# A change to a kernel

A Trainium2 kernel in raw Bass. Each change is traced through the code before it is run; then its result is given, and at the end why.

## The inputs

The reference program's inputs, by name, type and shape:

~~~text
x: float32 [6250, 128]
src: int32 [200000]
dst: int32 [200000]
edge_attr_64: float32 [200000, 64]
L0_gnn_W_e: float32 [64, 128]
L0_gnn_b_e: float32 [128]
L0_gnn_eps: float32 [1]
L0_gnn_W1: float32 [128, 256]
L0_gnn_b1: float32 [256]
L0_gnn_gamma: float32 [256]
L0_gnn_beta: float32 [256]
L0_gnn_W2: float32 [256, 128]
L0_gnn_b2: float32 [128]
L1_gnn_W0: float32 [128, 128]
L1_gnn_b0: float32 [128]
L1_gnn_W1: float32 [128, 128]
L1_gnn_b1: float32 [128]
L1_gnn_W2: float32 [128, 128]
L1_gnn_b2: float32 [128]
~~~

## The kernel

This version passes the check below. Parts that the changes do not touch are left out, as marked.

~~~python
from contextlib import ExitStack
import concourse.bass as bass
from concourse import mybir
F32 = mybir.dt.float32
F32R = mybir.dt.float32r
BF16 = mybir.dt.bfloat16
F16 = mybir.dt.float16
U8 = mybir.dt.uint8
U16 = mybir.dt.uint16
I32 = mybir.dt.int32
ALU = mybir.AluOpType
ACT = mybir.ActivationFunctionType
AX_X = mybir.AxisListType.X
P = 128
J = 8
GE = P * J
W = 72
R = 4
D = 20
DP = D // 4
HP = 4
HQ = HP // 2
ROWP = HP + 2
XB = 5
RB = 24
LB = 4
RE = 2
RING = 5
BEHIND = 2
ENDS = "DAPDADAPDADAP"
# ... lines 31 to 34 left out
PC = 7
CB = 25
BY_DVE = 4
WIDE = 2
# ... lines 39 to 44 left out
DIAG_AT = 16
# ... lines 46 to 49 left out
def build(nc, E, x_flat, x_rows, x_cols, src_slots, src_chunks, dst_rows, dst_slots, dst_chunks, edge_cols, we_rows, be_row, par_cols,
          w1_rows, w2_rows, wg_rows, b2_row, out):
    N, F = out.shape
    FE = edge_cols.shape[1] // 2
    H = w1_rows.shape[1]
    NT = cdiv(N, P)
    NP = NT * P
    NL = N - (NT - 1) * P
# ... lines 58 to 64 left out
    CH = G * J
    NCHK = cdiv(E, P)
    HC = NT * DP
    HB = NT * D
    NBLK = cdiv(N, D)
    LOOPS = NBLK * D
    NPR = cdiv(E, 2 * P)
    PIECES = NT // PC
    NCB = cdiv(NBLK, CB)
    LASTC = N - CB * D * (NCB - 1)
    NB = cdiv(N, 512)
    NB4 = cdiv(NT, 4)
# ... lines 77 to 80 left out
    x1s = nc.dram_tensor("x1_spill", (NP, F), F32)
# ... lines 82 to 84 left out
    with ExitStack() as ctx:
        def sb(name, shape, dt=F32):
            return ctx.enter_context(nc.sbuf_tensor(name, shape, dt))
        def sem(name):
            return ctx.enter_context(nc.semaphore(name))
        def here():
            return cdiv(nc.sbuf_base, 32) * 32
        ones = sb("ones", [P, P])
        ones_b = sb("ones_b", [P, P], BF16)
        ident = sb("ident", [P, P])
# ... lines 95 to 97 left out
        tiny = sb("tiny", [P, 1])
# ... lines 99 to 101 left out
        be = sb("be", [P, 2, F])
# ... lines 103 to 110 left out
        flag = sb("flag", [P, 4])
        sums = sb("sums", [1, 1])
        flag_i = sb("flag_i", [1, 2], I32)
# ... lines 114 to 116 left out
        stats = sb("stats", [P, NT, 6])
        stat2 = sb("stat2", [P, 2, NB, 6])
        mv = sb("mv", [P, NT, 2])
        rstd = sb("rstd", [P, NT])
        shift = sb("shift", [P, NT])
# ... lines 122 to 140 left out
        scale = sb("scale", [P, CH])
# ... lines 142 to 145 left out
        dead_end = nc.sbuf_base
        acc_at = here()
        acc = sb("acc", [P, 2, NA])
        z_at = here()
        z = sb("z", [P, 2, NP])
        hT = z[:, 0, :]
        dinv_r = acc[:, 1, 0:NP]
# ... lines 153 to 158 stand in the diff
        dst_c = zf[:, 3072:3072 + CH].bitcast(I32)
        src_c = zf[:, 4640:4640 + CH].bitcast(I32)
# ... lines 161 to 181 left out
        rowt_at = cdiv(wide_at + WIDE * PC * CB * D * 4, 32) * 32
        halves_at = rowt_at + 2 * 2 * 2048
        halves = nc.alloc_sbuf_tensor_at("halves", [P, 2, NT, F], F32R, offset=halves_at)
        rowt = nc.alloc_sbuf_tensor_at("rowt", [P, 2, 512], F32, offset=rowt_at)
        cut = nc.alloc_sbuf_tensor_at("cut", [P, 2, 512], F32, offset=rowt_at + 4096)
        wide = nc.alloc_sbuf_tensor_at("wide", [P, WIDE, PC, CB * D], F32R, offset=wide_at)
# ... lines 188 to 193 stand in the diff
        psS = ctx.enter_context(nc.psum_tensor("psS", [P, 512], F32))
        psT0 = psA[:, 4, :]
        psE = [psE0, psA[:, 0:2, :].rearrange("p b (a e) -> p (b a) e", e=P)]
        psT = [psT0, psA[:, 2, :]]
        ring = psA[:, :, :].rearrange("p b n -> p (b n)")
        win = psS[:, 0:2 * W].rearrange("p (a w) -> p a w", a=2)
# ... lines 200 to 214 left out
        step = sem("step")
# ... lines 216 to 250 left out
        o_ok = sem("o_ok")
        x1_ok = sem("x1_ok")
        x1_out = sem("x1_out")
        x1_back = sem("x1_back")
# ... lines 255 to 263 left out
        var_ok = sem("var_ok")
        dev_ok = sem("dev_ok")
# ... lines 266 to 269 left out
        over_ok = sem("over_ok")
        over_mm = sem("over_mm")
        flag_ok = sem("flag_ok")
        a_in = [sem(f"a_in{k}") for k in range(2)]
        looped = sem("looped")
        wide_ve = sem("wide_ve")
        wide_act = sem("wide_act")
# ... lines 277 to 281 left out
        d_taken = sem("d_taken")
        d_split = sem("d_split")
        d_out = sem("d_out")
        d_h = sem("d_h")
        f_mm = sem("f_mm")
        f_ok = sem("f_ok")
        fa_ok = sem("fa_ok")
# ... lines 289 to 294 stand in the diff
        SPE = [mybir.EngineType.SP]
        ACTE = [mybir.EngineType.Activation]
        PEE = [mybir.EngineType.PE]
# ... lines 298 to 307 left out
        def either(eng, engines, k, general_path):
            eng.wait_ge(flag_ok, k + 1)
            general = number(engines, flag_i[0:1, k:k + 1], 0, 1)
# ... lines 311 to 313 left out
                apart(eng)
        def size(g):
# ... lines 316 to 321 stand in the diff
            return sum(not alone(k) for k in range(q + 1))
        def ready_after(c):
            return min((PC * c + PC - 1) // 4 + 1, NB4 - 1)
        def blocks_in(b):
            return min(CB, NBLK - CB * b)
        def widen(q, b, t0, t1):
            nb = blocks_in(b)
            to = wide[:, q % WIDE, t0:t1, 0:nb * D].rearrange("p a (k d) -> p a k d", d=D // 2)
            c = q % PIECES
            fro = of_sources(b_slot(q), 0, nb, PC * c + t0, PC * c + t1).rearrange("p k (a d) -> p a k d", d=D // 2)
            return to, fro
        def of_sources(slot, k0, k1, t0, t1):
# ... lines 334 to 339 stand in the diff
            sp.dma_start(eaT[:, g % RE, :, :], edge_cols[g, :, :, :]).then_inc(ea_in[g % RE], 16)
        sem_s = {n: sem("s_" + n) for n in ("idx", "dst", "rel", "zero", "cols", "agg0", "stage", "ea", "rows", "prod",
                                              "sum", "msg", "relk", "hot", "mm", "done")}
        sem_g = {n: sem("g_" + n) for n in ("idx", "dst", "rel", "turn0", "h0", "hw", "row", "table", "self", "acc0", "stage", "rows",
                                              "relk", "hot", "mm", "done", "scaled", "h")}
# ... lines 345 to 357 left out
            act.wait_ge(sems["done"], at * KW + g * KW + 1)
# ... lines 359 to 366 left out
        def edge_columns(pe, slot, n):
            for half in range(2):
                pe.matmul(psE0[0:n, 4 * half:4 * half + 4, :].rearrange("p j f -> p (j f)"), ones_b[:, 0:n],
                          edge_bias[:, :, :].rearrange("p j f -> p (j f)"), start=True, stop=True)
                for q in range(2 * half, 2 * half + 2):
                    mm = pe.matmul(psE0[0:n, 2 * q:2 * q + 2, :].rearrange("p j f -> p (j f)"), eaT[:, slot, q, 0:n], we[:, :],
                                   start=False, stop=True, skip_group_check=True)
            return mm
        def general_window_mm(pe, sems, at, g, n, degrees):
            with pe.Fori(0, KW) as k:
                pe.wait_ge(sems["hot"], at * KW + g * KW + k + 1)
                pe.wait_ge(sems["done"], at * KW + g * KW + k + 1)
                for j in range(J):
                    mm = pe.matmul(psS[:, 0:W], g_rows[0:n, j, :], onehot[0:n, 0, j, :], start=(j == 0), stop=(j == J - 1))
                if degrees:
                    high = onehot[0:n, 0, :, :].bitcast(BF16).rearrange("p j (w h) -> p j w h", h=2)
                    for j in range(J):
                        mm = pe.matmul(psS[:, W:2 * W], ones_b[0:n, :], high[:, j, :, 1], start=(j == 0), stop=(j == J - 1))
                mm.then_inc(sems["mm"], 1)
# ... lines 386 to 394 left out
                ve.wait_ge(sems["mm"], at * KW + g * KW + k + 1)
# ... lines 396 to 399 left out
                ve.tensor_tensor(to, part, to, ALU.add).then_inc(sems["done"], 1)
# ... lines 401 to 405 left out
                sp.wait_ge(sem_s["done"], g * KW + 1)
# ... lines 407 to 409 left out
            sp.wait_ge(sem_s["done"], G * KW + 1)
# ... lines 411 to 426 left out
            pe.wait_ge(sem_s["done"], G * KW + 1)
        def general_sum_ve(ve):
# ... lines 429 to 433 left out
            ve.tensor_scalar(acc[:, 0, 0:NP], acc[:, 0, 0:NP], one_eps[:, 0:1], None, ALU.mult).then_inc(sem_s["agg0"], 1)
# ... lines 435 to 437 left out
            ve.engine_nop().then_inc(sem_s["done"], 1)
            ve.engine_nop().then_inc(sem_s["relk"], 1)
            def body(g, n):
# ... lines 441 to 443 left out
                ve.wait_ge(sem_s["done"], g * KW + 1)
                general_window_add(ve, sem_s, 0, g, n, True)
            general_groups(ve, body)
# ... lines 447 to 452 stand in the diff
                    sp.wait_ge(sem_g["row"], lay * NB4 + (b + 1))
# ... lines 454 to 463 stand in the diff
                act.wait_ge(sem_g["acc0"], lay * NB + NB)
                general_groups(act, lambda g, n: general_stage(act, sem_g, lay * G, g, n))
                for b in range(NB):
                    n = min(512, NP - 512 * b)
                    act.wait_ge(sem_g["scaled"], lay * NB + (b + 1))
# ... lines 469 to 474 stand in the diff
                n = min(8, NT - 8 * b)
                if b >= 2:
                    pe.wait_ge(sem_g["h0"], b - 1)
                for t in range(n):
                    mm = pe.transpose(psE[b % 2][:, t, :], x1b[:, 8 * b + t, :], ident[:, :])
                mm.then_inc(sem_g["turn0"], 1)
            pe.wait_ge(sem_g["h0"], NB8)
            for lay in range(3):
                if lay > 0:
                    pe.wait_ge(sem_g["h"], lay * NB)
                for b in range(NB4):
# ... lines 486 to 488 left out
                    for t in range(n):
                        mm = pe.matmul(psT[b % 2][:, P * t:P * t + P], hT[:, P * (4 * b + t):P * (4 * b + t) + P],
                                       wg[:, lay, :], start=True, stop=True)
                    mm.then_inc(sem_g["hw"], 1)
                for b in range(NB):
# ... lines 494 to 496 left out
                    mm = pe.matmul(psE[b % 2][:, 0:4, :].rearrange("p a e -> p (a e)")[:, 0:n], wg[:, lay, :],
                                   hT[:, 512 * b:512 * b + n], start=True, stop=True)
                    mm.then_inc(sem_g["self"], 1)
                def body(g, n):
                    pe.wait_ge(sem_g["rows"], 16 * J * (lay * G) + 16 * J * g + 16 * J)
                    apart(pe)
# ... lines 503 to 508 stand in the diff
            ve.tensor_copy(rel[0:TP, GF, :], g_dst[0:TP, GF, :]).then_inc(sem_g["rel"], 1)
            for b in range(NB8):
                n = min(8, NT - 8 * b)
                ve.wait_ge(sem_g["turn0"], b + 1)
                ve.tensor_copy(hT[:, 1024 * b:1024 * b + P * n], psE[b % 2][:, 0:n, :].rearrange("p a e -> p (a e)")
                               ).then_inc(sem_g["h0"], 1)
            ve.wait_ge(sem_g["rel"], 2)
            ve.engine_nop().then_inc(sem_g["done"], 1)
            ve.engine_nop().then_inc(sem_g["relk"], 1)
            for lay in range(3):
# ... lines 519 to 526 left out
                for b in range(NB):
                    n = min(512, NP - 512 * b)
                    ve.wait_ge(sem_g["self"], lay * NB + (b + 1))
                    ve.tensor_tensor(acc[:, 0, 512 * b:512 * b + n], psE[b % 2][:, 0:4, :].rearrange("p a e -> p (a e)")[:, 0:n],
                                     dinv_r[:, 512 * b:512 * b + n], ALU.mult).then_inc(sem_g["acc0"], 1)
# ... lines 532 to 534 left out
                ve.wait_ge(sem_g["done"], (lay + 1) * G * KW + 1)
                for b in range(NB):
                    n = min(512, NP - 512 * b)
# ... lines 538 to 543 stand in the diff
            sp.dma_start(idx[:, :, :], src_slots[:, :, :]).then_inc(idx_in, 16)
            for g in range(RE):
# ... lines 546 to 561 left out
            for s in range(G + 1):
                if s + RE < G:
                    load_ea(sp, s + RE)
                if s >= 1:
                    at = numbers(SPE, tab[2:3, HQ * (s - 1):HQ * s], 0, NBLK + 6)
# ... lines 567 to 576 left out
            for lay in range(3):
                for b in range(NCB):
# ... lines 579 to 581 left out
                    elif lay == 0 and b == 1:
                        for r in range(NB4):
                            n = min(4, NT - 4 * r)
                            sp.wait_ge(x1_ok, r + 1)
                            sp.dma_start(x1s[4 * r * P:(4 * r + n) * P, :].rearrange("(t p) f -> p t f", p=P),
                                         xn[:, 4 * r:4 * r + n, :]).then_inc(x1_out, 16)
                        sp.wait_ge(o_mm, NB4)
                    if q >= 2 * PIECES:
                        sp.wait_ge(wide_ve, shares_ve(q - PIECES - 1))
# ... lines 591 to 609 stand in the diff
                    allow_small_or_imprecise_dtypes=True).then_inc(const_ok, 1)
            gp.iota(iota_r[:, :, 0:2 * HC // ODD], [[2 * HC // ODD, ODD], [1, 2 * HC // ODD]], base=0, channel_multiplier=0,
                    allow_small_or_imprecise_dtypes=True).then_inc(const_ok, 1)
            gp.iota(pid[:, :], [[1, 1]], base=0, channel_multiplier=1,
                    allow_small_or_imprecise_dtypes=True).then_inc(const_ok, 1)
            gp.iota(iota_w[:, :], [[1, W]], base=0, channel_multiplier=0,
# ... lines 616 to 618 left out
            gp.memset(ones[:, :], 1.0).then_inc(const_ok, 1)
            gp.memset(ones_b[:, :], 1.0).then_inc(const_ok, 1)
            gp.memset(tiny[:, :], 1e-5).then_inc(const_ok, 1)
            gp.memset(csum[:, :, :], 0.0).then_inc(const_ok, 1)
            gp.wait_ge(idx_in, 16)
            for g in range(G):
                if g == 2:
                    gp.memset(acc[:, 1, :], 0.0).then_inc(deg0_ok, 1)
                    gp.memset(acc[:, 0, NP:NA], 0.0).then_inc(deg0_ok, 1)
                if g >= R:
                    gp.wait_ge(win_mm, g - R + 1)
                for j in range(J):
                    gp.indirect_dma_start(gath[0:size(g), g % R, j, :], None, x_flat[:, :],
                                          bass.IndirectOffsetOnAxis(ap=idx[0:size(g), g, j:j + 1], axis=0)
                                          ).then_inc(rows_in[g % R], 16)
            either(gp, POOLE, 0, general_sum_pool)
            for b in range(NB4):
                n = min(4, NT - 4 * b)
                gp.wait_ge(ln_inv, b + 1)
# ... lines 638 to 650 stand in the diff
            act.dma_start(be[:, 0, :], be_row.partition_broadcast(P)).then_inc(be_in, 16)
            act.dma_start(we[:, :], we_rows[:, :]).then_inc(we_in, 16)
# ... lines 653 to 677 left out
            def low_hots(s):
                if s >= LB:
                    act.wait_ge(chunk_mm, HQ * (s - LB + 1))
                for q in range(J):
                    ins = act.activation(lows[:, s % LB, q, :], iota_c[:, 0:P], ACT.Abs, bias=low2[:, J * s + q:J * s + q + 1], scale=-1.0)
# ... lines 683 to 689 left out
            for s in range(G):
                at = numbers(ACTE, tab[1:2, HQ * s:HQ * s + HQ], 0, (RING - 1) * 512)
# ... lines 692 to 709 left out
            def rectified_bn(b):
                n = min(512, N - 512 * b)
                for h in range(2):
                    act.activation(z[:, h, 512 * b:512 * b + n], z[:, h, 512 * b:512 * b + n], ACT.Relu,
                                   bias=bn[:, h, 3:4], scale=bn[:, h, 2:3]).then_inc(y_ok, 1)
# ... lines 715 to 719 left out
            for b in range(NB4 + 1):
# ... lines 721 to 724 left out
                if b == 6:
                    act.wait_ge(col_mm, 1)
                    act.activation(dinv_c[:, :], psS[:, 0:NT], ACT.Sqrt, bias=1.0).then_inc(dev_c, 1)
            def root_of_degrees(b):
                n = CB * D if b < NCB - 1 else LASTC
                part = dinv_r[:, CB * D * b:CB * D * b + n]
                act.activation(part, part, ACT.Sqrt, bias=1.0).then_inc(dev_r, 1)
            def widen_act(q, b):
                act.wait_ge(looped, q // PIECES + 1)
# ... lines 734 to 737 left out
                to, fro = widen(q, b, 0 if alone(q) else BY_DVE, PC)
                if q < NCB * PIECES:
# ... lines 740 to 745 stand in the diff
                if b == 0 and lay == 0:
                    act.wait_ge(x1_out, 16 * NB4)
                elif b == 0:
                    act.wait_ge(wide_used2, lay * NCB * PIECES)
                act.activation(halves[:, 0, 4 * b:4 * b + n, :], cut[:, b % 2, 0:P * n].rearrange("p (a e) -> p a e", a=n),
                               ACT.Copy).then_inc(d_high, 1)
            def relu_out(lay, b):
                n = CB * D if b < NCB - 1 else LASTC
                act.wait_ge(d_out, lay * NCB + (b + 1))
                act.activation(hT[:, CB * D * b:CB * D * b + n], rowt[:, b % 2, 0:n], ACT.Relu, bias=bg[:, lay:lay + 1]
                               ).then_inc(d_h, 1)
            for lay in range(3):
# ... lines 758 to 760 left out
                for g in range(NB4):
                    high_half(lay, g)
                    for c in range(PIECES - WIDE):
                        if ready_after(c) == g:
                            widen_act(unit(lay, 0, c + WIDE), 0)
                if lay == 0:
                    root_of_degrees(0)
                for b in range(1, NCB):
                    for c in range(PIECES):
# ... lines 770 to 791 stand in the diff
                pe.wait_ge(ea_in[g % RE], 16 * (g // RE + 1))
                if g >= 1:
                    pe.wait_ge(sum_ok, g)
                edge_columns(pe, g % RE, size(g)).then_inc(edge_mm, 1)
            def window(s):
# ... lines 797 to 801 left out
                if s == FLAG_STEP:
                    pe.wait_ge(bad_ok, 1)
                    pe.transpose(psS[0:1, 2 * P:3 * P], flag[:, 1:2], ident[:, :]).then_inc(over_mm, 1)
# ... lines 805 to 808 left out
            def chunk_pair(p, even_at, odd_at, clear_at):
# ... lines 810 to 818 left out
                for k in (2 * p, 2 * p + 1):
                    for half, at in enumerate((even_at, odd_at)):
                        mm = pe.matmul(ring[:, HC * half:][:, bass.ds(at, HC)], lows[:, (k // J) % LB, k % J, :], hot[:, k % RB, HC * half:HC * half + HC],
# ... lines 822 to 825 left out
            for t in range(2):
                mm = pe.matmul(psS[:, P * t:P * t + P], ones[:, :], diag[:, t, :], start=True, stop=True)
# ... lines 828 to 834 left out
            for s in range(G):
                row = 3 * HP * s
                at = numbers(PEE, tab[0:1, row:row + 3 * HP], 0, (RING - 1) * 512)
# ... lines 838 to 846 left out
            for b in range(NB):
# ... lines 848 to 850 left out
                for h in range(2):
                    mm = pe.matmul(psE[b % 2][:, 4 * h:4 * h + 4, :].rearrange("p a e -> p (a e)")[:, 0:n],
                                   w1[:, P * h:P * h + P], acc[:, 0, 512 * b:512 * b + n], start=True, stop=True)
                mm.then_inc(mlp_mm, 1)
            def second_product(b):
# ... lines 856 to 859 left out
                for t in range(4 * b, 4 * b + n):
                    m = min(P, N - P * t)
                    for h in range(2):
                        mm = pe.matmul(psT[b % 2][0:m, P * (t % 4):P * (t % 4) + P], z[:, h, P * t:P * t + m],
                                       w2[:, h, :], start=(h == 0), stop=(h == 1))
                mm.then_inc(o_mm, 1)
            def turned_rows(b):
# ... lines 867 to 870 left out
                for t in range(n):
                    mm = pe.transpose(psE[b % 2][:, t, :], xn[:, 4 * b + t, :], ident[:, :])
                mm.then_inc(t_mm, 1)
            for b in range(NB4 + 3):
                if b == 4:
                    pe.wait_ge(deg_in, 16)
                    pe.transpose(psS[:, 0:NT], degt[:, :], ident[0:NT, 0:NT]).then_inc(col_mm, 1)
# ... lines 878 to 883 left out
            def rows_times_weights(lay, b):
                n = min(4, NT - 4 * b)
                if lay > 0:
                    pe.wait_ge(d_h, (lay - 1) * NCB + min((512 * b + P * n - 1) // (CB * D), NCB - 1) + 1)
                if b >= 2:
                    pe.wait_ge(d_taken, lay * NB4 + (b - 1))
                for t in range(n):
# ... lines 891 to 896 stand in the diff
                for b in range(NCB):
                    n = CB * D if b < NCB - 1 else LASTC
                    if b >= 2:
# ... lines 900 to 905 stand in the diff
                            if alone(q):
                                if a == 0:
                                    pe.wait_ge(wide_act, q + 1)
                            elif a == 0:
                                pe.wait_ge(wide_ve, shares_ve(q))
                            elif a == BY_DVE:
                                pe.wait_ge(wide_act, q + 1)
                            if b == 0 and t % 4 == 0:
                                if t // 4 + 3 < NB4:
                                    rows_times_weights(lay, t // 4 + 3)
                                pe.wait_ge(d_split, lay * NB4 + (t // 4 + 1))
                                pe.wait_ge(d_high, lay * NB4 + (t // 4 + 1))
                            for half in range(2):
                                mm = pe.matmul(dest[:, 0:n], halves[:, half, t, :], wide[:, q % WIDE, a, 0:n],
                                               start=(t == 0 and half == 0), stop=True,
                                               skip_group_check=not (t == 0 and half == 0))
# ... lines 922 to 941 stand in the diff
            def link(ins):
                ins.then_inc(step, 1)
                steps[0] += 1
                ve.wait_ge(step, steps[0])
            ve.wait_ge(const_ok, N_CONST)
            link(ve.tensor_scalar(ident[:, :], iota_c[:, 0:P], pid[:, 0:1], None, ALU.is_equal))
            ve.tensor_scalar(diagonal[:, :], iota_c[:, 0:DIAG], pid[:, 0:1], float(DIAG_AT), ALU.subtract, ALU.is_equal
# ... lines 949 to 1080 left out
            for s in range(G):
                at = base_of(s)
# ... lines 1083 to 1101 left out
                if s == 8:
                    ve.wait_ge(x_in, 16)
                    ve.wait_ge(par_in, 16 * N_PAR)
                    for t0, t1, m in ((0, NT - 1, P), (NT - 1, NT, NL)):
                        ins = ve.tensor_tensor(xn[0:m, t0:t1, :], xn[0:m, t0:t1, :],
# ... lines 1107 to 1114 left out
            ve.engine_nop().then_inc(flag_ok, 1)
            either(ve, DVEE, 0, general_sum_ve)
            for b in range(NB):
                n = min(512, N - 512 * b)
                ve.wait_ge(z_ok, 2 * (b + 1))
                for h in range(2):
                    ve.bn_stats(stat2[:, h, b, :], z[:, h, 512 * b:512 * b + n]).then_inc(step, 1)
                    steps[0] += 1
            ve.wait_ge(step, steps[0])
            for h in range(2):
                ve.bn_aggr(bn[:, h, 0:2], stat2[:, h, :, :].rearrange("p b s -> p (b s)")).then_inc(bn_ok, 1)
            ve.wait_ge(root_ok, 2)
            for h in range(2):
                link(ve.reciprocal(bn[:, h, 2:3], bn[:, h, 2:3]))
                link(ve.tensor_tensor(bn[:, h, 2:3], bn[:, h, 2:3], cols[:, 2 + h:3 + h], ALU.mult))
# ... lines 1130 to 1153 stand in the diff
                part = xn[0:m, 4 * b:4 * b + n, :]
                ve.wait_ge(o_mm, b + 1)
                ve.tensor_tensor(part, psT[b % 2][0:m, 0:P * n].rearrange("p (a e) -> p a e", a=n), part, ALU.add
                                 ).then_inc(o_ok, 1)
                ve.wait_ge(o_ok, b + 1)
                for t in range(4 * b, 4 * b + n):
                    ve.bn_stats(stats[:, t, :], xn[:, t, :]).then_inc(ln_stat, 1)
                ve.wait_ge(ln_stat, 4 * b + n)
                for t in range(4 * b, 4 * b + n):
                    ins = ve.bn_aggr(mv[:, t, :], stats[:, t, :])
                ins.then_inc(ln_var, 1)
            def inverse(b):
                n = min(4, NT - 4 * b)
                ve.wait_ge(ln_dev, b + 1)
                ve.reciprocal(rstd[:, 4 * b:4 * b + n], rstd[:, 4 * b:4 * b + n]).then_inc(ln_ok, 1)
# ... lines 1169 to 1202 left out
            def add_self_loops(load):
# ... lines 1204 to 1207 left out
                for t in range(lo // P, cdiv(hi, P)):
                    k0, k1 = max(lo, P * t) // D, cdiv(min(hi, P * t + P), D)
                    part = of_sources(load % 2, k0 - CB * b, k1 - CB * b, t, t + 1)
                    at = DIAG_AT + D * k0 - P * t
                    ins = ve.tensor_tensor(part, diagonal[:, at:at + D * (k1 - k0)].rearrange("p (k d) -> p k d", d=D // 2), part, ALU.add)
                ins.then_inc(looped, 1)
            def low_half(lay, b):
# ... lines 1215 to 1217 left out
                if lay > 0 and b == 0:
                    ve.wait_ge(d_h, lay * NCB)
                if lay == 0 and b == 0:
                    ve.wait_ge(x1_out, 16 * NB4)
                ve.tensor_tensor(row.rearrange("p (a e) -> p a e", a=n), psT[b % 2][:, 0:P * n].rearrange("p (a e) -> p a e", a=n),
                                 dinv_c[:, 4 * b:4 * b + n].unsqueeze(2).to_broadcast([P, n, F]), ALU.mult
                                 ).then_inc(d_taken, 1)
                ve.wait_ge(d_taken, lay * NB4 + (b + 1))
# ... lines 1226 to 1230 left out
                if lay > 0 and b == 0:
                    ve.wait_ge(wide_used2, lay * NCB * PIECES)
# ... lines 1233 to 1238 stand in the diff
                    ve.wait_ge(inv_r, b + 1)
                ve.wait_ge(wide_used2, unit(lay, b, PIECES))
                if b >= 2:
                    ve.wait_ge(d_h, lay * NCB + (b - 1))
                ve.tensor_tensor(rowt[:, b % 2, 0:n], psE[b % 2][:, 0:4, :].rearrange("p a e -> p (a e)")[:, 0:n],
                                 dinv_r[:, CB * D * b:CB * D * b + n], ALU.mult).then_inc(d_out, 1)
            for lay in range(3):
# ... lines 1246 to 1251 left out
                ve.wait_ge(d_split, lay * NB4 + NB4)
                add_self_loops(lay * NCB + 1)
                if lay == 0:
                    inverse_root(0)
                for b in range(1, NCB):
                    for c in range(PIECES):
                        widen_ve(unit(lay, b, c), b)
                        if lay == 0 and c == min(4, PIECES - 1):
# ... lines 1260 to 1265 stand in the diff
                    for c in range(WIDE):
                        widen_ve(unit(lay + 1, 0, c), 0)
                scale_out(lay, NCB - 1)
                if lay == 0:
# ... lines 1270 to 1290 stand in the diff
    from concourse.bass_utils import run_bass_kernel_spmd
    nc = bacc.Bacc("TRN2", target_bir_lowering=False, num_devices=1)
# ... lines 1293 to 1296 left out
    groups, tiles = cdiv(e, GE), cdiv(n, P)
# ... lines 1298 to 1324 left out
    build(nc, E=e, out=out, **args)
    ran = run_bass_kernel_spmd(nc, [arrays], core_ids=[0])
    return ran.results[0]["out_0"]
~~~

## The check

Each version is built for the chip and then run in the instruction-level simulator with its race detector on. The run must end, and the outputs must be finite and agree with the reference within bounds. A version can fail by a data race, a semaphore race, a deadlock, NaN or inf, wrong values, a read of memory that it has not written, or a refusal by the build. The simulator fills memory that was never written with NaN and refuses most reads of bytes that still belong to an earlier tile.

## Change 1, to the kernel above

~~~diff
--- before.py
+++ after.py
@@ -153,6 +153,7 @@
         zf = z[:, :, :].rearrange("p a n -> p (a n)")
         gath = work[:, 0:R * J * F].rearrange("p (r j f) -> p r j f", r=R, j=J)
         eaT = work[:, 4096:4096 + RE * HP * P].rearrange("p (r j e) -> p r j e", r=RE, j=HP)
+        onehot_at = here()
         onehot = sb("onehot", [P, 2, J, W])
         held = sb("held", [P, 2, W])
         dst_r = zf[:, 0:4 * ROWP * P].rearrange("p (t c e) -> p t c e", t=2, c=ROWP).bitcast(I32)
@@ -188,6 +189,9 @@
         counts = [nc.alloc_sbuf_tensor_at(f"counts{i}", [P, CB, HB], U8, offset=at)
                   for i, at in enumerate((acc_at, z_at + NP * 4))]
         x1b = z[:, 1, :].rearrange("p (t f) -> p t f", t=NT)
+        ends_at = (onehot_at, onehot_at + 4 * F * 4, halves_at + 2 * NT * F * 4)
+        last_rows = [nc.alloc_sbuf_tensor_at(f"last_rows{i}", [P, 4, F], F32, offset=at) for i, at in enumerate(ends_at)]
+        assert 2 * 4 * F * 4 <= 2 * J * W * 4 and ends_at[2] + 4 * F * 4 <= dead_end
         assert halves_at + 2 * NT * F * 4 <= dead_end and CB * HB <= NP * 4
         psE0 = ctx.enter_context(nc.psum_tensor("psE0", [P, J, P], F32))
         psA = ctx.enter_context(nc.psum_tensor("psA", [P, 5, 512], F32))
@@ -289,6 +293,19 @@
         fp_ok = sem("fp_ok")
         move_ok = sem("move_ok")
         out_in = sem("out_in")
+        g_stat = sem("g_stat")
+        g_mean = sem("g_mean")
+        g_inv = sem("g_inv")
+        e_in = sem("e_in")
+        e_mm = sem("e_mm")
+        e_sum = sem("e_sum")
+        e_stat = sem("e_stat")
+        e_var = sem("e_var")
+        e_dev = sem("e_dev")
+        e_inv = sem("e_inv")
+        e_move = sem("e_move")
+        e_ok = sem("e_ok")
+        e_out = sem("e_out")
         N_CONST = 9
         N_PAR = 4
         POOLE = [mybir.EngineType.Pool]
@@ -316,6 +333,8 @@
             return P if g < GF else TP
         def unit(lay, b, c):
             return (lay * NCB + b) * PIECES + c
+        def tiles_of(b):
+            return [t for t in range(NT) if min((P * t + P - 1) // (CB * D), NCB - 1) == b]
         def alone(q):
             return WIDE <= q % (NCB * PIECES) < PIECES
         def shares_ve(q):
@@ -334,6 +353,14 @@
             return counts[slot][:, k0:k1, :].rearrange("p k (h n) -> p (k h) n", h=2)[:, :, t0 * (D // 2):t1 * (D // 2)]
         def b_slot(q):
             return (q // PIECES) % 2
+        def store_rows(sp, b):
+            tiles = tiles_of(b)
+            sp.wait_ge(e_ok, b + 1)
+            whole = [t for t in tiles if t < NT - 1]
+            sp.dma_start(out[whole[0] * P:(whole[-1] + 1) * P, :].rearrange("(t p) f -> p t f", p=P),
+                         last_rows[b % 3][:, 0:len(whole), :]).then_inc(e_out, 16)
+            if tiles[-1] == NT - 1:
+                sp.dma_start(out[(NT - 1) * P:N, :], last_rows[b % 3][0:NL, len(tiles) - 1, :]).then_inc(e_out, 16)
         def load_ea(sp, g):
             if g >= RE:
                 sp.wait_ge(edge_mm, g - RE + 1)
@@ -447,6 +474,9 @@
             ve.wait_ge(sem_s["done"], G * KW + 1)
         def general_layers_sp(sp):
             general_index_loads(sp, sem_g, True)
+            sp.wait_ge(wide_ve, shares_ve(unit(2, NCB - 1, PIECES - 1)))
+            sp.wait_ge(wide_act, unit(2, NCB - 1, PIECES))
+            sp.dma_start(x1b[:, :, :], x1s[:, :].rearrange("(t p) f -> p t f", p=P)).then_inc(x1_back, 16)
             for lay in range(3):
                 for b in range(NB4):
                     n = min(4, NT - 4 * b)
@@ -454,10 +484,25 @@
                     sp.dma_start(hws[4 * b * P:(4 * b + n) * P, :].rearrange("(t p) f -> p t f", p=P),
                                  xn[:, 4 * b:4 * b + n, :]).then_inc(sem_g["table"], 16)
             sp.wait_ge(sem_g["table"], 48 * NB4)
+            for b in range(NB4):
+                n = min(4, NT - 4 * b)
+                sp.wait_ge({"D": f_ok, "A": fa_ok, "P": fp_ok}[ENDS[b]], ENDS[:b + 1].count(ENDS[b]))
+                if b < NB4 - 1:
+                    sp.dma_start(out[4 * b * P:4 * (b + 1) * P, :].rearrange("(t p) f -> p t f", p=P),
+                                 x1b[:, 4 * b:4 * b + n, :]).then_inc(out_in, 16)
+                else:
+                    sp.dma_start(out[(NT - 1) * P:N, :], x1b[0:NL, NT - 1, :]).then_inc(out_in, 16)
+            sp.wait_ge(out_in, 16 * NB4)
         def general_layers_pool(gp):
             for lay in range(3):
                 gp.wait_ge(sem_g["table"], (lay + 1) * (16 * NB4))
                 general_groups(gp, lambda g, n: general_gather(gp, sem_g, hws[:, :], lay * G, g, n))
+            gp.wait_ge(move_ok, 1)
+            for b in range(NB4):
+                if ENDS[b] == "P":
+                    for t in range(4 * b, min(4 * b + 4, NT)):
+                        ins = gp.tensor_scalar(x1b[:, t, :], x1b[:, t, :], rstd[:, t:t + 1], shift[:, t:t + 1], ALU.mult, ALU.add)
+                    ins.then_inc(fp_ok, 1)
         def general_layers_act(act):
             act.wait_ge(sem_g["idx"], 16)
             for lay in range(3):
@@ -469,6 +514,14 @@
                     act.activation(hT[:, 512 * b:512 * b + n], acc[:, 0, 512 * b:512 * b + n], ACT.Relu,
                                    bias=bg[:, lay:lay + 1]).then_inc(sem_g["h"], 1)
                 act.wait_ge(sem_g["h"], lay * NB + NB)
+            act.wait_ge(var_ok, 1)
+            act.activation(rstd[:, :], mv[:, :, 1], ACT.Sqrt, bias=tiny[:, 0:1]).then_inc(dev_ok, 1)
+            act.wait_ge(move_ok, 1)
+            for b in range(NB4):
+                if ENDS[b] == "A":
+                    for t in range(4 * b, min(4 * b + 4, NT)):
+                        ins = act.activation(x1b[:, t, :], x1b[:, t, :], ACT.Identity, bias=shift[:, t:t + 1], scale=rstd[:, t:t + 1])
+                    ins.then_inc(fa_ok, 1)
         def general_layers_pe(pe):
             pe.wait_ge(x1_back, 16)
             for b in range(NB8):
@@ -503,6 +556,14 @@
                     general_window_mm(pe, sem_g, lay * G, g, n, False)
                 general_groups(pe, body)
             pe.wait_ge(sem_g["h"], 3 * NB)
+            for b in range(NB4):
+                n = min(4, NT - 4 * b)
+                if b >= 2:
+                    pe.wait_ge(o_ok, NB4 + b - 1)
+                for t in range(n):
+                    mm = pe.transpose(psT[b % 2][:, P * t:P * t + P], hT[:, P * (4 * b + t):P * (4 * b + t) + P],
+                                      ident[:, :])
+                mm.then_inc(f_mm, 1)
         def general_layers_ve(ve):
             ve.wait_ge(sem_g["dst"], 16)
             ve.tensor_copy(rel[:, 0:GF, :], g_dst[:, 0:GF, :]).then_inc(sem_g["rel"], 1)
@@ -538,6 +599,29 @@
                     ve.tensor_tensor(acc[:, 0, 512 * b:512 * b + n], acc[:, 0, 512 * b:512 * b + n],
                                      dinv_r[:, 512 * b:512 * b + n], ALU.mult).then_inc(sem_g["scaled"], 1)
                 ve.wait_ge(sem_g["h"], lay * NB + NB)
+            ve.wait_ge(x1_back, 16)
+            for b in range(NB4):
+                n = min(4, NT - 4 * b)
+                ve.wait_ge(f_mm, b + 1)
+                ve.tensor_tensor(x1b[:, 4 * b:4 * b + n, :], psT[b % 2][:, 0:P * n].rearrange("p (a e) -> p a e", a=n),
+                                 x1b[:, 4 * b:4 * b + n, :], ALU.add).then_inc(o_ok, 1)
+            ve.wait_ge(o_ok, 2 * NB4)
+            for t in range(NT):
+                ve.bn_stats(stats[:, t, :], x1b[:, t, :]).then_inc(g_stat, 1)
+            for t in range(NT):
+                ve.wait_ge(g_stat, NT)
+                ve.bn_aggr(mv[:, t, :], stats[:, t, :]).then_inc(g_mean, 1)
+            ve.wait_ge(g_mean, NT)
+            ve.engine_nop().then_inc(var_ok, 1)
+            ve.wait_ge(dev_ok, 1)
+            ve.reciprocal(rstd[:, :], rstd[:, :]).then_inc(g_inv, 1)
+            ve.wait_ge(g_inv, 1)
+            ve.scalar_tensor_tensor(shift[:, :], mv[:, :, 0], -1.0, rstd[:, :], ALU.mult, ALU.mult).then_inc(move_ok, 1)
+            for b in range(NB4):
+                if ENDS[b] == "D":
+                    for t in range(4 * b, min(4 * b + 4, NT)):
+                        ins = ve.tensor_scalar(x1b[:, t, :], x1b[:, t, :], mv[:, t, 0:1], rstd[:, t:t + 1], ALU.subtract, ALU.mult)
+                    ins.then_inc(f_ok, 1)
         block = ctx.enter_context(nc.Block())
         @block.sync
         def _(sp):
@@ -591,19 +675,12 @@
                         sp.wait_ge(wide_act, q - PIECES)
                     nb = blocks_in(b)
                     sp.dma_start(counts[b_slot(q)][:, 0:nb, :], adj[:, CB * b + 2:CB * b + 2 + nb, :]).then_inc(a_in[b_slot(q)], 16)
-            sp.wait_ge(wide_ve, shares_ve(unit(2, NCB - 2, PIECES - 1)))
-            sp.wait_ge(wide_act, unit(2, NCB - 1, 0))
-            sp.dma_start(x1b[:, :, :], x1s[:, :].rearrange("(t p) f -> p t f", p=P)).then_inc(x1_back, 16)
+                    if lay == 2 and b >= 3:
+                        store_rows(sp, b - 3)
+            for b in range(NCB - 3, NCB):
+                store_rows(sp, b)
+            sp.wait_ge(e_out, 16 * (NCB + 1))
             either(sp, SPE, 1, general_layers_sp)
-            for b in range(NB4):
-                n = min(4, NT - 4 * b)
-                sp.wait_ge({"D": f_ok, "A": fa_ok, "P": fp_ok}[ENDS[b]], ENDS[:b + 1].count(ENDS[b]))
-                if b < NB4 - 1:
-                    sp.dma_start(out[4 * b * P:4 * (b + 1) * P, :].rearrange("(t p) f -> p t f", p=P),
-                                 x1b[:, 4 * b:4 * b + n, :]).then_inc(out_in, 16)
-                else:
-                    sp.dma_start(out[(NT - 1) * P:N, :], x1b[0:NL, NT - 1, :]).then_inc(out_in, 16)
-            sp.wait_ge(out_in, 16 * NB4)
         @block.gpsimd
         def _(gp):
             gp.iota(iota_c[:, :], [[1, 2 * HC]], base=0, channel_multiplier=0,
@@ -638,13 +715,25 @@
                 for t in range(4 * b, 4 * b + n):
                     ins = gp.tensor_scalar(xn[:, t, :], xn[:, t, :], rstd[:, t:t + 1], shift[:, t:t + 1], ALU.mult, ALU.add)
                 ins.then_inc(x1_ok, 1)
+            gp.wait_ge(x1_out, 16 * NB4)
+            gp.wait_ge(d_split, 3 * NB4)
+            def load_rows(b):
+                tiles = tiles_of(b)
+                if b >= 3:
+                    gp.wait_ge(e_out, 16 * (b - 2))
+                gp.dma_start(last_rows[b % 3][:, 0:len(tiles), :],
+                             x1s[tiles[0] * P:(tiles[-1] + 1) * P, :].rearrange("(t p) f -> p t f", p=P)).then_inc(e_in, 16)
+            load_rows(0)
+            load_rows(1)
+            for b in range(NCB):
+                if b + 2 < NCB:
+                    load_rows(b + 2)
+                gp.wait_ge(e_inv, b + 1)
+                for i, t in enumerate(tiles_of(b)):
+                    ins = gp.tensor_scalar(last_rows[b % 3][:, i, :], last_rows[b % 3][:, i, :], rstd[:, t:t + 1], shift[:, t:t + 1],
+                                           ALU.mult, ALU.add)
+                ins.then_inc(e_ok, 1)
             either(gp, POOLE, 1, general_layers_pool)
-            gp.wait_ge(move_ok, 1)
-            for b in range(NB4):
-                if ENDS[b] == "P":
-                    for t in range(4 * b, min(4 * b + 4, NT)):
-                        ins = gp.tensor_scalar(x1b[:, t, :], x1b[:, t, :], rstd[:, t:t + 1], shift[:, t:t + 1], ALU.mult, ALU.add)
-                    ins.then_inc(fp_ok, 1)
         @block.scalar
         def _(act):
             act.dma_start(dst_r[:, :, :, :].rearrange("p t c e -> p t (c e)"), dst_rows[:, :, :]).then_inc(dst_in, 16)
@@ -740,6 +829,11 @@
                     act.activation(to, fro, ACT.Copy, accum_out=csum[:, 1, q:q + 1]).then_inc(wide_act, 1)
                 else:
                     act.activation(to, fro, ACT.Copy).then_inc(wide_act, 1)
+            def last_deviation(b):
+                tiles = tiles_of(b)
+                act.wait_ge(e_var, b + 1)
+                act.activation(rstd[:, tiles[0]:tiles[-1] + 1], mv[:, tiles[0]:tiles[-1] + 1, 1], ACT.Sqrt, bias=tiny[:, 0:1]
+                               ).then_inc(e_dev, 1)
             def high_half(lay, b):
                 n = min(4, NT - 4 * b)
                 act.wait_ge(d_cut, lay * NB4 + b + 1)
@@ -770,22 +864,18 @@
                         widen_act(unit(lay, b, c), b)
                         if lay == 0 and c == min(3, PIECES - 1):
                             root_of_degrees(b)
+                        if lay == 2 and b >= 2 and c == 1:
+                            last_deviation(b - 2)
                         if c == min(2, PIECES - 1):
                             relu_out(lay, b - 1)
                 if lay < 2:
                     for c in range(WIDE):
                         widen_act(unit(lay + 1, 0, c), 0)
                 relu_out(lay, NCB - 1)
+            last_deviation(NCB - 2)
+            last_deviation(NCB - 1)
             act.wait_ge(d_h, 3 * NCB)
             either(act, ACTE, 1, general_layers_act)
-            act.wait_ge(var_ok, 1)
-            act.activation(rstd[:, :], mv[:, :, 1], ACT.Sqrt, bias=tiny[:, 0:1]).then_inc(dev_ok, 1)
-            act.wait_ge(move_ok, 1)
-            for b in range(NB4):
-                if ENDS[b] == "A":
-                    for t in range(4 * b, min(4 * b + 4, NT)):
-                        ins = act.activation(x1b[:, t, :], x1b[:, t, :], ACT.Identity, bias=shift[:, t:t + 1], scale=rstd[:, t:t + 1])
-                    ins.then_inc(fa_ok, 1)
         @block.tensor
         def _(pe):
             def edge_product(g):
@@ -891,6 +981,15 @@
                     mm = pe.matmul(psT[b % 2][:, P * t:P * t + P], hT[:, P * (4 * b + t):P * (4 * b + t) + P],
                                    wg[:, lay, :], start=True, stop=True)
                 mm.then_inc(d_hw, 1)
+            def last_turn(b):
+                pe.wait_ge(d_h, 2 * NCB + b + 1)
+                if b == 0:
+                    pe.wait_ge(d_taken, 3 * NB4)
+                if b >= 2:
+                    pe.wait_ge(e_sum, b - 1)
+                for i, t in enumerate(tiles_of(b)):
+                    mm = pe.transpose(psT[b % 2][:, P * i:P * i + P], hT[:, P * t:P * t + P], ident[:, :])
+                mm.then_inc(e_mm, 1)
             for lay in range(3):
                 for b in range(3):
                     rows_times_weights(lay, b)
@@ -900,6 +999,12 @@
                         pe.wait_ge(d_out, lay * NCB + (b - 1))
                     dest = psE[b % 2][:, 0:4, :].rearrange("p a e -> p (a e)")
                     for c in range(PIECES):
+                        if lay == 2 and b == 1 and c == 1:
+                            pe.wait_ge(over_ok, 1)
+                            pe.matmul(psS[:, 0:1], ones[:, :], flag[:, 2:3], start=True, stop=True)
+                            pe.transpose(psA[0:1, 3, 0:P], flag[:, 0:1], ident[:, :]).then_inc(over_mm, 1)
+                        if lay == 2 and b >= 1 and c == PIECES - 2:
+                            last_turn(b - 1)
                         q = unit(lay, b, c)
                         for a in range(PC):
                             t = PC * c + a
@@ -922,20 +1027,9 @@
                             if a == BY_DVE - 1:
                                 mm.then_inc(wide_used, 1)
                         mm.then_inc(wide_used2, 1)
-            pe.wait_ge(over_ok, 1)
-            pe.wait_ge(d_taken, 3 * NB4)
-            pe.matmul(psS[:, 0:1], ones[:, :], flag[:, 2:3], start=True, stop=True)
-            pe.transpose(psT0[0:1, 0:P], flag[:, 0:1], ident[:, :]).then_inc(over_mm, 1)
-            pe.wait_ge(d_h, 3 * NCB)
+            last_turn(NCB - 1)
+            pe.wait_ge(e_sum, NCB)
             either(pe, PEE, 1, general_layers_pe)
-            for b in range(NB4):
-                n = min(4, NT - 4 * b)
-                if b >= 2:
-                    pe.wait_ge(o_ok, NB4 + b - 1)
-                for t in range(n):
-                    mm = pe.transpose(psT[b % 2][:, P * t:P * t + P], hT[:, P * (4 * b + t):P * (4 * b + t) + P],
-                                      ident[:, :])
-                mm.then_inc(f_mm, 1)
         @block.vector
         def _(ve):
             steps = [0]
@@ -1130,24 +1224,6 @@
                 link(ve.tensor_tensor(bn[:, h, 3:4], bn[:, h, 0:1], bn[:, h, 2:3], ALU.mult))
                 link(ve.tensor_tensor(bn[:, h, 3:4], cols[:, 4 + h:5 + h], bn[:, h, 3:4], ALU.subtract))
             ve.engine_nop().then_inc(bn_ok, 1)
-            def normalise(turn_, rows_, done):
-                for t in range(NT):
-                    ve.bn_stats(stats[:, t, :], rows_[:, t, :]).then_inc(step, 1)
-                for t in range(NT):
-                    ve.wait_ge(step, steps[0] + NT)
-                    ve.bn_aggr(mv[:, t, :], stats[:, t, :]).then_inc(step, 1)
-                steps[0] += 2 * NT
-                ve.wait_ge(step, steps[0])
-                ve.engine_nop().then_inc(var_ok, 1)
-                ve.wait_ge(dev_ok, turn_ + 1)
-                link(ve.reciprocal(rstd[:, :], rstd[:, :]))
-                ve.scalar_tensor_tensor(shift[:, :], mv[:, :, 0], -1.0, rstd[:, :], ALU.mult, ALU.mult).then_inc(move_ok, 1)
-                for b in range(NB4):
-                    if ENDS[b] == "D":
-                        for t in range(4 * b, min(4 * b + 4, NT)):
-                            ins = ve.tensor_scalar(rows_[:, t, :], rows_[:, t, :], mv[:, t, 0:1], rstd[:, t:t + 1], ALU.subtract,
-                                                   ALU.mult)
-                        ins.then_inc(done, 1)
             def residual_and_moments(b):
                 n = min(4, NT - 4 * b)
                 m = P if b < NB4 - 1 else NL
@@ -1233,6 +1309,26 @@
                 ve.tensor_tensor(halves[:, 1, 4 * b:4 * b + n, :], row.rearrange("p (a e) -> p a e", a=n),
                                  cut[:, b % 2, 0:P * n].rearrange("p (a e) -> p a e", a=n), ALU.subtract
                                  ).then_inc(d_split, 1)
+            def last_sums(b):
+                tiles = tiles_of(b)
+                n = len(tiles)
+                ve.wait_ge(e_mm, b + 1)
+                ve.wait_ge(e_in, 16 * (b + 1))
+                ve.tensor_tensor(last_rows[b % 3][:, 0:n, :], psT[b % 2][:, 0:P * n].rearrange("p (a e) -> p a e", a=n),
+                                 last_rows[b % 3][:, 0:n, :], ALU.add).then_inc(e_sum, 1)
+                ve.wait_ge(e_sum, b + 1)
+                for i, t in enumerate(tiles):
+                    ve.bn_stats(stats[:, t, :], last_rows[b % 3][:, i, :]).then_inc(e_stat, 1)
+                ve.wait_ge(e_stat, tiles[-1] + 1)
+                for t in tiles:
+                    ins = ve.bn_aggr(mv[:, t, :], stats[:, t, :])
+                ins.then_inc(e_var, 1)
+            def last_inverse(b):
+                tiles = slice(tiles_of(b)[0], tiles_of(b)[-1] + 1)
+                ve.wait_ge(e_dev, b + 1)
+                ve.reciprocal(rstd[:, tiles], rstd[:, tiles]).then_inc(e_move, 1)
+                ve.wait_ge(e_move, b + 1)
+                ve.scalar_tensor_tensor(shift[:, tiles], mv[:, tiles, 0], -1.0, rstd[:, tiles], ALU.mult, ALU.mult).then_inc(e_inv, 1)
             def scale_out(lay, b):
                 n = CB * D if b < NCB - 1 else LASTC
                 if lay == 0:
@@ -1260,6 +1356,16 @@
                             inverse_root(b)
                         if c == 1:
                             scale_out(lay, b - 1)
+                        if lay == 2 and b >= 2 and c == 2:
+                            last_inverse(b - 2)
+                        if lay == 2 and b == 1 and c == 3:
+                            ve.wait_ge(over_mm, 2)
+                            link(ve.tensor_reduce(flag[0:1, 3:4], psA[0:1, 3, 0:P], AX_X, ALU.max))
+                            link(ve.tensor_scalar(sums[:, :], psS[0:1, 0:1], float(E + LOOPS), None, ALU.not_equal))
+                            link(ve.tensor_tensor(flag[0:1, 3:4], flag[0:1, 3:4], sums[:, 0:1], ALU.add))
+                            ve.tensor_scalar(flag_i[0:1, 1:2], flag[0:1, 3:4], 0.0, None, ALU.is_gt).then_inc(flag_ok, 1)
+                        if lay == 2 and c == PIECES - 1:
+                            last_sums(b - 1)
                         if c == min(5, PIECES - 1) and lay * NCB + b + 1 < 3 * NCB:
                             add_self_loops(lay * NCB + b + 1)
                 if lay < 2:
@@ -1270,21 +1376,11 @@
                     ve.wait_ge(wide_act, NCB * PIECES)
                     ve.wait_ge(wide_ve, shares_ve(NCB * PIECES - 1))
                     ve.tensor_reduce(flag[:, 2:3], csum[:, :, :].rearrange("p e q -> p (e q)"), AX_X, ALU.add).then_inc(over_ok, 1)
-            ve.wait_ge(over_mm, 2)
-            link(ve.tensor_reduce(flag[0:1, 3:4], psT0[0:1, 0:P], AX_X, ALU.max))
-            link(ve.tensor_scalar(sums[:, :], psS[0:1, 0:1], float(E + LOOPS), None, ALU.not_equal))
-            link(ve.tensor_tensor(flag[0:1, 3:4], flag[0:1, 3:4], sums[:, 0:1], ALU.add))
-            ve.tensor_scalar(flag_i[0:1, 1:2], flag[0:1, 3:4], 0.0, None, ALU.is_gt).then_inc(flag_ok, 1)
+            last_sums(NCB - 1)
+            last_inverse(NCB - 2)
+            last_inverse(NCB - 1)
             ve.wait_ge(d_h, 3 * NCB)
             either(ve, DVEE, 1, general_layers_ve)
-            ve.wait_ge(x1_back, 16)
-            for b in range(NB4):
-                n = min(4, NT - 4 * b)
-                ve.wait_ge(f_mm, b + 1)
-                ve.tensor_tensor(x1b[:, 4 * b:4 * b + n, :], psT[b % 2][:, 0:P * n].rearrange("p (a e) -> p a e", a=n),
-                                 x1b[:, 4 * b:4 * b + n, :], ALU.add).then_inc(o_ok, 1)
-            ve.wait_ge(o_ok, 2 * NB4)
-            normalise(0, x1b, f_ok)
 def kernel(**inputs):
     import numpy as np
     import concourse.bacc as bacc
~~~

### Trace

1. Hunks in order, no judgement.
   - `onehot_at` recorded; three `last_rows` slots of [P, 4, F] placed, two over `onehot` and one after `halves`, with an assert.
   - Thirteen semaphores `g_*` and `e_*`; `tiles_of(b)`; `store_rows` (SP, `last_rows` to `out`, `e_out`).
   - The old final phase (x1b reload, transposes, sums, normalise, stores) moves into `general_layers_*`.
   - SP: `store_rows(b - 3)` in layer 2, three more at the end, then a wait on `e_out`.
   - Pool: `load_rows` (`x1s` to `last_rows`, `e_in`) and the affine step with `e_ok`.
   - ACT: `last_deviation`. PE: `last_turn`, and the flag products moved to psS and psA bank 3.
   - DVE: `last_sums`, `last_inverse`, moved flag arithmetic; the old tail is removed.

2. Shapes. `ENDS` has 13 letters and indexes NB4, and `PIECES = NT // PC`. NT = 49 gives NB4 = 13 and PIECES = 7. CB*D = 500 and N lies in 6145..6272, so NCB = 13. `tiles_of`: b=0 gives 0..2; b=1 gives 3..6 (tile 6 ends at 895, tile 7 at 1023); b=6 gives 23..26; b=10 gives 39..41; b=11 gives 42..45; b=12 gives 46..48. The total is 3 + 36 + 3 + 4 + 3 = 49, never above four tiles. Four tiles of 128 fp32 fill one 2 KiB bank of psT, and they fit a `last_rows` slot.

3. Placement. With F = P = 128, a slot is 4*128*4 = 2048 bytes; two slots take 4096 against 2*8*72*4 = 4608 in `onehot`. The third is bounded by `ends_at[2] + 4 * F * 4 <= dead_end`; the layout lines that would give its total are left out. The general path rewrites `onehot`. Could that meet a late store? SP waits `e_out` at 16*(13+1) = 224 before its general index loads, and general DVE starts at `ve.wait_ge(sem_g["dst"], 16)`. Block 12 issues two stores, so 14 DMAs make exactly 224.

4. PE banks. `psA[0:1, 3, 0:P]` is bank 3; psT uses banks 4 and 2, and psE[1] uses banks 0 and 1. The transposed flag meets none of those. `last_turn(0)` waits `d_taken` at 39, so `low_half` has drained psT. `last_turn(2)` waits `e_sum` at 1, freeing psT[0]. DVE reads PSUM as only one tensor input of `last_sums`; Pool touches SBUF only.

5. Is there a cycle? At layer 2, b=1: DVE c=1 scales block 0, ACT c=2 makes `d_h` 27, PE c=5 runs `last_turn(0)`, and DVE c=6 runs `last_sums(0)`. At b=2, ACT c=1 runs `last_deviation(0)` and DVE c=2 runs `last_inverse(0)`. Pool raises `e_ok` to 1; SP needs it at its b=3, after issuing counts for block 3. DVE requires block 4's counts only around block 3's c=5, later than the inverse of block 1. At the end, `load_rows(12)` in Pool trip 10 waits `e_out` 160 from stores 0..9, and SP issues store 9 in its b=12 trip. No printed wait closes a cycle.

6. `e_out` shares one semaphore among stores. Can another store fill a count? Pool trip b runs `load_rows(b + 2)`, waiting `e_out >= 16*b` for b = 1..10, before `e_ok` becomes b+1. Store b needs that `e_ok`. In trip 1 the wait is 16, and store 1 cannot yet have been issued. In trip 10 it is 160, with stores 0..9 issued and 10 still held. Stores 10, 11 and both of 12 can overlap, but the only later wait is the total 224. Each wait here has one possible set of increments.

7. `e_in` gets the same question. Pool issues:
   `load_rows(0)`, `load_rows(1)`, then in trip 0 `load_rows(2)`.
   The guard is `if b >= 3: gp.wait_ge(e_out, ...)`, so none of the three waits on anything between them. All use `.then_inc(e_in, 16)`. DVE's `last_sums(0)` does `ve.wait_ge(e_in, 16 * (b + 1))`, that is 16, while up to three DMAs with 48 increments are outstanding.

8. Might Pool's queue order make 16 mean load 0? The Trainium skill's DMA page says each DMA's 16 increments come from engines that finish independently, that two DMAs in flight on one semaphore can satisfy a count before the earlier one has wholly landed, and that one semaphore per in-flight slot is needed. It shows stale partitions measured from this pattern. So load 1's or load 2's early increments can complete the first 16, and `last_rows[0]` may be incomplete when DVE adds into it.

9. Does another wait order load 0 before `last_sums(0)`? DVE has waited `e_mm` 1, from PE, which waited `d_h` and `d_taken`; neither chain includes a completion of the loads. Pool's first `e_inv` wait comes after all three issues and follows DVE's sum. Elapsed time is long, since the loads start after `d_split` 39 and the sum is a block later, but elapsed time is no ordering. Thus loads 0, 1 and 2 remain ambiguous at wait 16.

10. Middle trip. `load_rows(3)` waits `e_out` 16, which follows sum 0 but not load 1's or load 2's completion. At `last_sums(1)` the wait is 32, with loads 1, 2 and possibly 3 outstanding. Load 4 follows store 1, hence sum 1. The overlap persists through the ring. The earlier ring `ea_in[g % RE]` has one semaphore per slot, and the `a_in` pair likewise, unlike this one.

11. Remaining places. `e_stat` is waited at 3, 7, ..., 49, all from DVE's in-order bn_stats. `e_move` and `e_inv` have one producer each in trip order. The x1s read follows the full `x1_out` count of 208. Slots are reused only after the store of b-3. Pool's earlier read of rstd precedes its loads in program order, but the Pool page says consecutive Pool instructions are not a barrier between cores; `x1_ok` feeds SP's spill and thus `x1_out`, which Pool waits.

12. Weighing: the unprinted space sum is only a possibility. The `e_in` ambiguity is present on every schedule of the issue code and is met at the first `last_sums`. An ordering checker should report that the wait for 16 can be met by increments of different loads. The stale read of `last_rows` is its consequence, so a semaphore race is forecast ahead of a data race.

Verdict before the run: it fails with a semaphore race (chance of passing: 7 in 100).

### Result

The version failed with a semaphore race.

~~~text
SemaphoreRace: DVE (I-56126) waits for semaphore $202 e_in >= 16, which can be met by Pool (I-8770) (incremented it to 16) and also by Pool (I-8772) (incremented it to 48): on hardware the wait may pass after either.
~~~

## Trying a fix

Step 7 found this fault: DVE I-56126 is the `e_in >= 16` wait of `last_sums(0)`; Pool I-8770 and I-8772, which bring the count to 16 and 48, fit `load_rows(0)` and `load_rows(2)`. Each `last_rows` slot gets its own semaphore, so that the three preloads can still overlap, as they are meant to.

~~~diff
--- before.py
+++ after.py
@@ -297,5 +297,5 @@
         g_mean = sem("g_mean")
         g_inv = sem("g_inv")
-        e_in = sem("e_in")
+        e_in = [sem(f"e_in{k}") for k in range(3)]
         e_mm = sem("e_mm")
         e_sum = sem("e_sum")
@@ -723,5 +723,5 @@
                     gp.wait_ge(e_out, 16 * (b - 2))
                 gp.dma_start(last_rows[b % 3][:, 0:len(tiles), :],
-                             x1s[tiles[0] * P:(tiles[-1] + 1) * P, :].rearrange("(t p) f -> p t f", p=P)).then_inc(e_in, 16)
+                             x1s[tiles[0] * P:(tiles[-1] + 1) * P, :].rearrange("(t p) f -> p t f", p=P)).then_inc(e_in[b % 3], 16)
             load_rows(0)
             load_rows(1)
@@ -1314,5 +1314,5 @@
                 n = len(tiles)
                 ve.wait_ge(e_mm, b + 1)
-                ve.wait_ge(e_in, 16 * (b + 1))
+                ve.wait_ge(e_in[b % 3], 16 * (b // 3 + 1))
                 ve.tensor_tensor(last_rows[b % 3][:, 0:n, :], psT[b % 2][:, 0:P * n].rearrange("p (a e) -> p a e", a=n),
                                  last_rows[b % 3][:, 0:n, :], ALU.add).then_inc(e_sum, 1)
~~~

Each slot now counts only its own loads. Load b waits for store b - 3, which follows `e_ok`, `e_inv` and the sum that waited for load b - 3, so two loads never overlap on one semaphore. The `e_out` waits already have unique counts. Two semaphores are added: from $202, the printed list and both dictionaries reach about 245, so 256 likely suffices. A hidden slot overlap or general-path fault remains possible. Chance of passing: 77 in 100.

The patched version passed the check.

The pass confirms that one `e_in` semaphore per slot removes the reported race, and it showed no second fault; the patched version was not run on a chip. This is a cure: the three preloads still overlap, and nothing of the change is given up. The 245 is the highest semaphore number counted from $202 before the two are added; with them it is 247. Both assume consecutive numbers, which the run does not show. Nor does the printed result show whether the general path ran. The printed `e_out` waits need no such split.

## Why change 1 failed

The deciding rule follows from the Trainium skill's DMA page: a completion count identifies a transfer only if no transfer that the wait does not count, and that is ordered neither after the wait nor after the transfers it counts, can be in flight and add to it.

Before the change, the final phase read `x1b` after one reload and a wait for its full 16 on `x1_back`. No second load could fill that count.

A run on a chip could go wrong too: that page reports stale partitions measured on trn2 from this pattern, so `last_rows[0]` could be summed before it is complete.

The trace in hindsight. The forecast was right. Steps 7 and 8 decided it. Step 1 is loose on one point: only the transposed flag changed its bank, since the product with `flag[:, 2:3]` went to psS before the change too. Step 9 rightly refused elapsed time as an order. Step 6 recounts correctly: Pool waits 16 to 160 on `e_out` with no later store issued, and 14 stores make 224. The patched version leaves `e_out` as one semaphore and passes, which agrees with that step. Step 2 inferred NT = 49 and NCB = 13 from `ENDS` and the loop bounds, and step 3 left the space total open because layout lines are left out. The patched version keeps the placement and its assert, so that doubt is settled. It also keeps the banks of step 4 and, apart from the split `e_in`, the wait order of step 5, and it finishes.

To carry over. When a change adds a ring of DMA-filled slots with loads issued ahead, count how many loads can be outstanding on one semaphore at each consumer's wait. If one of them is a load that the wait does not count, and that is ordered neither after the wait nor after the loads it counts, a cumulative count does not identify the slot that landed. Then give each in-flight slot its own semaphore, or order the uncounted load after the wait or after the loads that it counts. A wait for the total of all the transfers, such as `e_out` at 224, is sound on one semaphore.
